# A change to a kernel

A Trainium2 kernel in raw Bass. Each change is traced through the code before it is run; then its result is given, and at the end why.

## The inputs

From the reference program:

~~~python
kernel_name = 'mk_adaln_ffn_d2_seqx_r4_870a35'
~~~

The reference program's inputs, by name, type and shape:

~~~text
x: float32 [4, 512, 512]
fside_BxSxS_0: float32 [4, 512, 512]
cond_512: float32 [4, 128]
L0_cond_w: float32 [512]
L0_cond_u: float32 [512]
L0_ffn_gate_w: float32 [16, 512]
L0_ffn_w1: float32 [16, 352, 512]
L0_ffn_w2: float32 [16, 512, 352]
L0_ffn_w3: float32 [16, 352, 512]
L0_ffn_sw1: float32 [704, 512]
L0_ffn_sw2: float32 [512, 704]
L0_ffn_sw3: float32 [704, 512]
L1_cond_w: float32 [512]
L1_cond_u: float32 [512]
L1_ffn_w1: float32 [2048, 512]
L1_ffn_b1: float32 [2048]
L1_ffn_ln_g: float32 [2048]
L1_ffn_ln_b: float32 [2048]
L1_ffn_w2: float32 [512, 2048]
L1_ffn_b2: float32 [512]
~~~

## The kernel

This version passes the check below. Parts that the changes do not touch are left out, as marked.

~~~python
from contextlib import ExitStack
import concourse.bass as bass
from concourse import mybir
P = 128
# ... lines 5 to 10 stand in the diff
AX_X = mybir.AxisListType.X
B, T, C = 4, 512, 512
CK = C // P
TT = T // P
NT = B * TT
E, TOPK = 16, 2
F = 352
FT = 3
SF = 704
SFT = 6
INNER = 2048
IK = INNER // P
NBLK = (B * T * TOPK + E * (P - 1)) // P
SLOTS = NBLK * P
PIECE = 1024
NPIECE = C * INNER // P // PIECE
# ... lines 27 to 32 stand in the diff
def f32(ap):
    return ap.bitcast(F32)
def build(nc, xT, kT, x, cond, wu, gate, sw13, sw2, w13, w2, wp, b1, lng, lnb, b2, out,
          xslots, yslots, yshared):
    with ExitStack() as ctx:
        base = nc.sbuf_base
        base += -base % 64
        top = [base]
        def region(nbytes):
            at = top[0]
            top[0] += nbytes + (-nbytes % 32)
            return at
# ... lines 45 to 51 stand in the diff
        def place(offset, tensors):
            got = []
            for name, shape, dt in tensors:
                got.append(at(name, shape, dt, offset))
                offset += size(shape, dt) + (-size(shape, dt) % 64)
            return got, offset
        def keep(name, shape, dt):
            return at(name, shape, dt, region(size(shape, dt)))
        ident = keep("ident", [P, P], F32)
# ... lines 61 to 72 left out
        wscale = keep("wscale", [P, 2], F32)
        winv = keep("winv", [P, 2, NPIECE], F32)
        A = region(2 * 4 * (2 * CK * SF + SFT * C))
        Bx = region(2 * 2 * CK * T * 4)
        Ch = region(2 * SFT * T * 4)
        D = region(NT * C * 4)
        W = region(40960)
        Y = region(2 * C * 4)
        assert top[0] <= nc.sbuf_usable_end, (top[0], nc.sbuf_usable_end)
        ratio = at("ratio", [P, B * CK, T], F32, Bx)
        wq = at("wq", [P, NW, PIECE], BF16, W)
        w1q, w2q = wq[:, 0:NPIECE], wq[:, NPIECE:NW]
        y_sb = at("y_sb", [P, 2, C], F32, Y)
        def wait(eng, sem, value):
            if type(value) is not int or value > 0:
                eng.wait_ge(sem, value)
        class Sems:
            def __init__(self, tag):
                self.tag, self.made = tag, {}
            def __getitem__(self, name):
                if name not in self.made:
                    self.made[name] = nc.alloc_semaphore(name=f"{self.tag}_{name}")
                return self.made[name]
        with ExitStack() as st:
# ... lines 97 to 101 left out
            block = st.enter_context(nc.Block())
            @block.sync
            def _(sp):
                sp.dma_start(cond_sb[:], cond).then_inc(s["small_in"], 16)
                sp.dma_start(wu_sb[:], wu).then_inc(s["small_in"], 16)
            @block.gpsimd
            def _(pool):
                pool.memset(ones[:], 1.0).then_inc(s["tables"], 1)
                pool.memset(ident[:], 0.0).then_inc(s["tables"], 1)
                pool.wait_ge(s["tables"], 2)
                pool.affine_select(out=ident[:], in_=ident[:], compare_op=ALU.not_equal, fill=1.0, base=0,
                                   pattern=[[-1, P]], channel_multiplier=1).then_inc(s["tables"], 1)
            @block.tensor
            def _(pe):
                pe.wait_ge(s["small_in"], 32)
                pe.wait_ge(s["tables"], 1)
                pe.matmul(ps_c[:, 0:B], ones[:], cond_sb[:], start=True, stop=True).then_inc(s["cond_sum"], 1)
            @block.scalar
            def _(act):
                act.wait_ge(s["small_in"], 32)
                wv = wu_sb[:].rearrange("p (l k) c -> p l k c", k=2)[:, :, 0, :]
                act.activation(ea[:], wv, ACT.Exp).then_inc(s["exp_w"], 1)
                act.wait_ge(s["exp_w"], 1)
                act.activation(ea[:], ea[:], ACT.Exp, scale=-1.0).then_inc(s["exp_w"], 1)
                act.wait_ge(s["cond_sum"], 1)
                act.activation(tf[:], ps_c[:, 0:B], ACT.Exp, scale=-1.0).then_inc(s["exp_s"], 1)
            @block.vector
            def _(dve):
                dve.wait_ge(s["exp_s"], 1)
                dve.tensor_scalar(tf[:], tf[:], 1.0, None, ALU.add).then_inc(s["tf"], 1)
                dve.wait_ge(s["tf"], 1)
                dve.reciprocal(tf[:], tf[:]).then_inc(s["tf"], 1)
# ... lines 134 to 197 left out
                dve.tensor_tensor(fw[:], fw[:], uv[:, p], ALU.add).then_inc(s["step"], 1)
# ... lines 199 to 211 left out
        with ExitStack() as st:
# ... lines 213 to 249 left out
            ps_t = st.enter_context(nc.psum_tensor("ps_t", [P, TT, P], F32))
            ps_l = st.enter_context(nc.psum_tensor("ps_l", [P, 512], F32))
            ps_u = st.enter_context(nc.psum_tensor("ps_u", [P, 2, 2, T], F32))
            ps_y = st.enter_context(nc.psum_tensor("ps_y", [P, 2, C], F32))
# ... lines 254 to 430 left out
                def step(ins):
                    ins.then_inc(s["route"], 1)
                    done[0] += 1
                    dve.wait_ge(s["route"], done[0])
# ... lines 435 to 440 left out
                    dve.tensor_tensor(probs[:], probs[:], over_experts(top_[:]), ALU.subtract).then_inc(s["centred"], 1)
# ... lines 442 to 574 left out
        with ExitStack() as st:
# ... lines 576 to 599 left out
            ps_h = st.enter_context(nc.psum_tensor("ps_h", [P, 4, P], F32))
            ps_1 = st.enter_context(nc.psum_tensor("ps_1", [P, 512], F32))
            ps_3 = st.enter_context(nc.psum_tensor("ps_3", [P, 512], F32))
            ps_o = st.enter_context(nc.psum_tensor("ps_o", [P, 2, C], F32))
# ... lines 604 to 658 left out
                def store(i, p):
                    sp.wait_ge(s["y_evicted"], i + 1)
                    sp.dma_start(yslots[ds(i * P, P)], y_sb[:, p]).then_inc(s[f"y_out{p}"], 16)
# ... lines 662 to 771 left out
            def _(dve):
# ... lines 773 to 801 left out
                    dve.tensor_tensor_scan(o, d, i_, 0.0, ALU.mult, ALU.add).then_inc(s["step"], 1)
# ... lines 803 to 824 left out
                def late(u, p, part):
# ... lines 826 to 837 left out
                        dve.tensor_tensor(fw[:], fw[:], uv[:], ALU.add).then_inc(s["step"], 1)
                        dve.wait_ge(s["step"], STEPS * u + 6)
                        dve.tensor_scalar(fw[:, 1], fw[:, 1], 1e-8, None, ALU.max).then_inc(s["step"], 1)
                    if part == 2:
                        dve.wait_ge(s["step"], STEPS * u + 7)
                        dve.reciprocal(fw[:, 1], fw[:, 1]).then_inc(s["step"], 1)
# ... lines 844 to 857 left out
                dve.memset(hid[:, F:FT * P], 0.0).then_inc(s["up_done"], 1)
                dve.memset(hid[:, 0:F], 0.0).then_inc(s["down_done"], 1)
# ... lines 860 to 868 left out
            def _(pe):
                def turn_x(i, p):
                    pe.wait_ge(s[f"rows_in{p}"], 8 * (i - p) + 16)
                    if not is_first(i):
                        pe.wait_ge(s["a_lo"], i)
                    for c in range(CK):
                        last = pe.transpose(ps_x[:, c], rows_in[:, p, c * P:(c + 1) * P], ident[:])
                    last.then_inc(s["x_turned"], 1)
                def turn_h(i):
# ... lines 878 to 880 left out
                    for f in range(FT):
                        last = pe.transpose(ps_h[:, f], hid[:, f * P:(f + 1) * P], ident[:])
                    last.then_inc(s["h_turned"], 1)
                def up(i, p, n):
                    pe.wait_ge(s["a_lo"], i + 1)
                    for c in range(CK):
                        pe.wait_ge(*lo_count(n, c))
                        for w, ps in enumerate((ps_1, ps_3)):
                            hi, lo = (buffer(v, n, c)[:, w * F:(w + 1) * F] for v in (wuh, wul))
                            for k, (l_, r_) in enumerate(((ah, hi), (ah, lo), (al, hi))):
                                last = pe.matmul(ps[:, 0:F], l_[:, p, c], r_, start=(c == 0 and k == 0),
                                                 stop=(c == CK - 1 and k == 2))
                    last.then_inc(s["up_done"], 1)
                def down(i, p, n):
                    pe.wait_ge(s["b_lo"], i + 1)
                    pe.wait_ge(s["pool_lo"], NG * n + NG)
                    if type(i) is not int or i >= 2:
                        pe.wait_ge(s["y_evicted"], i - 1)
                    for f in range(FT):
                        r = rows(f)
                        hi, lo = (buffer(v, n, f)[0:r] for v in (wdh, wdl))
                        for k, (l_, r_) in enumerate(((bh, hi), (bh, lo), (bl, hi))):
                            last = pe.matmul(ps_o[:, p], l_[0:r, f], r_, start=(f == 0 and k == 0),
                                             stop=(f == FT - 1 and k == 2))
                    last.then_inc(s["down_done"], 1)
                def turn_of(i):
                    return pe.value_load(turn[0:1, ds(i)], min_val=0, max_val=E - 1)
                def body(i, p, u, part):
# ... lines 909 to 914 left out
                        turn_h(i - 1)
                    up(i, p, n)
                    if not is_first(i):
                        down(i - 1, 1 - p, n_before)
                pe.wait_ge(s["up_done"], 1)
                turn_x(0, 0)
# ... lines 921 to 1283 stand in the diff
        return np.asarray(inputs[name])
    def by_channel(v):
        return v.reshape(B, T, CK, P).transpose(0, 2, 3, 1)
    def column(v):
        return v.reshape(CK, P).T
    def up_weights(w1, w3):
        return np.concatenate([w1, w3], axis=-2).swapaxes(-1, -2).reshape(*w1.shape[:-2], CK, P, -1)
    arrays = {
# ... lines 1292 to 1304 left out
        "b1": a("L1_ffn_b1").reshape(1, INNER),
        "lng": a("L1_ffn_ln_g").reshape(1, INNER),
        "lnb": a("L1_ffn_ln_b").reshape(1, INNER),
        "b2": a("L1_ffn_b2").reshape(1, C),
# ... lines 1309 to 1319 left out
    args.append(nc.dram_tensor("yshared", (NT, P, C), F32, kind="Internal").ap())
# ... lines 1321 to 1323 left out
~~~

## The check

Each version is built for the chip and then run in the instruction-level simulator with its race detector on. The run must end, and the outputs must be finite and agree with the reference within bounds. A version can fail by a data race, a semaphore race, a deadlock, NaN or inf, wrong values, a read of memory that it has not written, or a refusal by the build. The simulator fills memory that was never written with NaN and refuses most reads of bytes that still belong to an earlier tile.

## Change 1, to the kernel above

~~~diff
--- before.py
+++ after.py
@@ -5,6 +5,7 @@
 F32 = mybir.dt.float32
 F32R = mybir.dt.float32r
 BF16 = mybir.dt.bfloat16
+F16 = mybir.dt.float16
 I32 = mybir.dt.int32
 ALU = mybir.AluOpType
 ACT = mybir.ActivationFunctionType
@@ -27,6 +28,8 @@
 NW = 2 * NPIECE
 ROUND = 12582912.0
 EPS = 1e-5
+ROUND16 = 1536.0
+TINY = 1e-5 * EPS ** 0.5
 BR = P
 def ds(i, n=1):
     return bass.ds(i, n)
@@ -45,7 +48,7 @@
         def at(name, shape, dt, offset):
             return nc.alloc_sbuf_tensor_at(name, shape, dt, offset=offset)
         def size(shape, dt):
-            n = 2 if dt == BF16 else 4
+            n = 2 if dt in (BF16, F16) else 4
             for s in shape[1:]:
                 n *= s
             return n
@@ -921,363 +924,320 @@
                 every_block(pe, body)
                 turn_h(NBLK - 1)
                 down(NBLK - 1, (NBLK - 1) % 2, turn_of(NBLK - 1))
-        (x1, z1), end = place(A, [("x1", [P, NT, C], F32), ("z1", [P, NT, C], F32)])
-        assert end <= Bx
-        (alpha, quant1, ssq, amax1, half, minus1, consts, halfalpha, ident_b), _ = place(Y, [
-            ("alpha", [P, NT], F32), ("quant1", [P, NT], F32), ("ssq", [P, NT], F32),
-            ("amax1", [P, NT], F32), ("half", [P, NT], F32), ("minus1", [P, NT], F32),
-            ("consts", [P, 6], F32), ("halfalpha", [P, NT], F32), ("ident_b", [P, P], BF16)])
-        big, end = place(Bx, [
-            ("lng_sb", [P, INNER], F32), ("lnb_sb", [P, INNER], F32), ("b2_sb", [P, C], F32),
-            ("pre", [P, INNER], F32), ("hid5", [P, 2, INNER], F32),
-            ("moved", [P, INNER], F32), ("junk", [P, INNER], BF16), ("hq", [P, INNER], BF16),
-            ("hqT", [P, IK, P], BF16), ("moved1", [P, C], F32), ("xq", [P, C], BF16),
-            ("xqT", [P, 2, CK, P], BF16), ("out_sb", [P, 2, C], F32), ("arow", [BR, 2, P], F32R),
-            ("arows", [BR, NT, P], F32R), ("brow", [BR, INNER], F32R)])
-        lng_sb, lnb_sb, b2_sb, pre, hid5, moved, junk, hq, hqT, moved1, xq, xqT, out_sb, arow, arows, brow = big
-        assert end <= W, (end, W)
         with ExitStack() as st:
-            s = Sems("g")
-            (ya, yb, ysh, xin, sig), end = place(Ch, [
-                ("ya", [P, 2, C], F32), ("yb", [P, 2, C], F32), ("ysh", [P, 2, C], F32),
-                ("xin", [P, 2, C], F32), ("sig", [P, 2, C], F32)])
-            assert end <= D
-            (square, inv, rstd1, ia, ia_hi, winv1, acols), end = place(D, [
-                ("square", [P, C], F32), ("inv", [P, NT], F32), ("rstd1", [P, NT], F32), ("ia", [P, NT], F32),
-                ("ia_hi", [P, NT], F32R), ("winv1", [P, 1], F32), ("acols", [P, NT, BR], F32)])
-            assert end <= Bx + (W - Bx) - 4 * (NT * P + INNER), "free of arows and brow"
-            braw = at("braw", [BR, INNER], F32, W + 32768)
-            ps_r = st.enter_context(nc.psum_tensor("ps_r4", [P, 2, CK, P], F32))
-            ps_a = st.enter_context(nc.psum_tensor("ps_a", [BR, NT, P], F32))
-            PARTS = (slice(0, NT - 4), slice(NT - 4, NT))
+            s = Sems("f")
+            RING, LEAD = 4, 5
+            groups = [(t, t + 2) for t in range(0, NT, 2)]
+            group_of = {t: g for g, v in enumerate(groups) for t in range(*v)}
+            STATS = 6
+            (x1, hid5, pre, lng_sb, hq), end = place(A, [
+                ("x1", [P, NT, C], F32), ("hid5", [P, 2, INNER], F32), ("pre", [P, INNER], F32),
+                ("lng_sb", [P, INNER], F32), ("hq", [P, INNER], F16)])
+            assert end <= Bx
+            (lnb_sb, ya, yb, z1, brow, hqT, junk, sig), end = place(Ch, [
+                ("lnb_sb", [P, INNER], F32), ("ya", [P, RING, C], F32), ("yb", [P, RING, C], F32),
+                ("z1", [P, RING, C], F32), ("brow", [BR, INNER], F32R), ("hqT", [P, IK, P], BF16),
+                ("junk", [P, 2, INNER], BF16), ("sig", [P, 2, C], F32)])
+            assert end <= W
+            (out_sb, xqT, xq, ident_h, wh, half), end = place(W + 32768, [
+                ("out_sb", [P, 2, C], F32), ("xqT", [P, 2, CK, P], BF16), ("xq", [P, C], F16),
+                ("ident_h", [P, P], F16), ("wh", [P, 1], F32), ("half", [P, NT], F32)])
+            assert end <= Y
+            (acols, arow, junk1), end = place(Y, [
+                ("acols", [P, RING, BR], F32R), ("arow", [BR, 2, P], F32R), ("junk1", [P, C], BF16)])
+            assert end <= top[0]
+            names = ("ssq", "ms1", "rstd1", "amax1", "m1", "quant1", "halfalpha", "ia", "gsum", "negmu", "vsum", "msv",
+                     "rstd", "amax2", "m2", "quant2", "hsum", "ms2", "r2", "beta")
+            stats_, end = place(top[0], [(n, [P, NT], F32) for n in names])
+            assert end <= nc.sbuf_usable_end
+            (ssq, ms1, rstd1, amax1, m1, quant1, halfalpha, ia, gsum, negmu, vsum, msv,
+             rstd, amax2, m2, quant2, hsum, ms2, r2, beta) = stats_
+            braw = at("braw", [BR, INNER], F32, A + 4 * (NT * C + 2 * INNER))
+            ps_i = st.enter_context(nc.psum_tensor("ps_i", [P, INNER], F32))
+            ps_k = st.enter_context(nc.psum_tensor("ps_k", [P, IK // 2, P], F16))
+            ps_z = st.enter_context(nc.psum_tensor("ps_z", [P, C], F32))
+            ps_r = st.enter_context(nc.psum_tensor("ps_rt", [P, CK, P], F32))
+            ps_m = st.enter_context(nc.psum_tensor("ps_m", [P, 512], F32))
+            ps_a = ps_m[:, 0:P]
+            ps_q = ps_m[:, 2 * P:4 * P].bitcast(F16).rearrange("p (c n) -> p c n", c=CK)
             block = st.enter_context(nc.Block())
+            FIRST, LAST = -LEAD - 2, NT + 1
+            def there(t):
+                return 0 <= t < NT
+            def nth(t):
+                return t // RING + 1
+            def col(v, t):
+                return v[:, t:t + 1]
+            def steps(step):
+                for t in range(FIRST, LAST + 1):
+                    step(t)
             @block.sync
             def _(sp):
-                for t in range(NT):
-                    p = t % 2
-                    if t >= 2:
-                        sp.wait_ge(s[f"x_and_shared{p}"], t // 2)
-                    if t == 4:
-                        sp.wait_ge(s["filled"], 2)
-                        for r in (0, 32, 64):
-                            sp.dma_start(braw[r:r + 1], b1).then_inc(s["b_in"], 16)
-                    sp.dma_start(ysh[:, p], yshared[t]).then_inc(s[f"rows_in{p}"], 16)
-                    sp.dma_start(xin[:, p], x[t]).then_inc(s[f"rows_in{p}"], 16)
+                def base(t):
+                    if t >= RING:
+                        sp.wait_ge(s["summed"], 2 * (t - RING + 1))
+                    sp.dma_start(x1[:, t], yshared[t]).then_inc(s[f"base_in{t % RING}"], 16)
+                def store(t):
+                    sp.wait_ge(s["out_ready"], t + 1)
+                    sp.dma_start(out[t], out_sb[:, t % 2]).then_inc(s[f"out{t % 2}"], 16)
+                for t in range(RING):
+                    base(t)
+                sp.dma_start(lng_sb[:], lng.to_broadcast([P, INNER])).then_inc(s["rows_in"], 16)
+                sp.dma_start(lnb_sb[:], lnb.to_broadcast([P, INNER])).then_inc(s["rows_in"], 16)
+                sp.wait_ge(s["filled"], 1)
+                for r in (0, 32, 64):
+                    sp.dma_start(braw[r:r + 1], b1).then_inc(s["b_in"], 16)
+                for t in range(FIRST, LAST + 1):
+                    if there(t - 2):
+                        store(t - 2)
+                    if t + LEAD + RING >= RING and there(t + LEAD + RING):
+                        base(t + LEAD + RING)
+                for p in range(2):
+                    sp.wait_ge(s[f"out{p}"], 16 * NT // 2)
             @block.gpsimd
             def _(pool):
-                for t in range(NT):
-                    p = t % 2
-                    if t >= 2:
-                        pool.wait_ge(s["summed"], 2 * (t - 1))
+                def gather(t):
+                    p = t % RING
+                    wait(pool, s["summed"], 2 * (t - RING + 1))
                     for k, dst in enumerate((ya, yb)):
                         pool.indirect_dma_start(dst[:, p], None, yslots, bass.IndirectOffsetOnAxis(
                             ap=slot[:, k, t:t + 1], axis=0)).then_inc(s[f"gathered{p}"], 16)
-                    if p == 0:
-                        pool.wait_ge(s["rows_in0"], 32 * (t // 2 + 1))
-                        pool.tensor_tensor(x1[:, t], xin[:, 0], ysh[:, 0], ALU.add).then_inc(s["x_and_shared0"], 1)
-                    if t == 1:
+                    pool.wait_ge(s[f"base_in{p}"], 16 * nth(t))
+                    pool.dma_start(x1[:, t], x[t], accum_op=ALU.add).then_inc(s[f"gathered{p}"], 16)
+                def add_b2(t):
+                    pool.wait_ge(s["sigx"], t + 1)
+                    wait(pool, s["out_ready"], t - 1)
+                    pool.dma_start(x1[:, t], b2.to_broadcast([P, C]), accum_op=ALU.add).then_inc(s[f"b2_added{t % 2}"], 16)
+                def step(t):
+                    if there(t - 1):
+                        pool.wait_ge(s["sq"], 2 * t)
+                        pool.tensor_tensor(col(r2, t - 1), col(ms2, t - 1), half[:, 0:1], ALU.pow).then_inc(s["r2"], 1)
+                    if there(t):
+                        pool.wait_ge(s["mid"], 4 * t + 4)
+                        pool.tensor_tensor(col(rstd, t), col(msv, t), half[:, 0:1], ALU.pow).then_inc(s["rstd"], 1)
+                    if there(t + LEAD + 2):
+                        gather(t + LEAD + 2)
+                    if t == FIRST:
+                        pool.memset(braw[:], 0.0).then_inc(s["filled"], 1)
+                        pool.memset(f32(acols[:]), 0.0).then_inc(s["filled"], 1)
                         pool.memset(half[:], -0.5).then_inc(s["filled"], 1)
-                        pool.memset(braw[:], 0.0).then_inc(s["filled"], 1)
-                    if t == 2:
-                        pool.memset(acols[:], 0.0).then_inc(s["filled"], 1)
-                    if t == 3:
-                        pool.tensor_copy(ident_b[:], ident[:]).then_inc(s["filled"], 1)
-                pool.wait_ge(s["filled"], 1)
-                for n, v in enumerate(PARTS):
-                    pool.wait_ge(s["mean_square"], n + 1)
-                    pool.tensor_tensor(rstd1[:, v], ssq[:, v], half[:, v], ALU.pow).then_inc(s["rstd"], 1)
-            @block.tensor
-            def _(pe):
-                for t in range(NT):
-                    wait(pe, s["mixed"], t - 1)
-                    for c in range(CK):
-                        last = pe.transpose(ps_r[:, t % 2, c], ratio[:, CK * (t // TT) + c, (t % TT) * P:(t % TT + 1) * P], ident[:])
-                    last.then_inc(s["ratio_turned"], 1)
-                for n, v in enumerate(PARTS):
-                    pe.wait_ge(s["acols"], 3 * n + 3)
-                    for t in range(v.start, v.stop):
-                        last = pe.transpose(ps_a[:, t], acols[:, t], ident[:])
-                    last.then_inc(s["a_turned"], 1)
+                    if t == FIRST + 1:
+                        pool.tensor_copy(ident_h[:], ident[:]).then_inc(s["filled"], 1)
+                        pool.wait_ge(s["filled"], 4)
+                    g = t + LEAD - 1
+                    if there(g) and g % 2:
+                        v = slice(*groups[group_of[g]])
+                        pool.wait_ge(s["ms1"], group_of[g] + 1)
+                        pool.tensor_tensor(rstd1[:, v], ms1[:, v], half[:, v], ALU.pow).then_inc(s["rstd1"], 1)
+                    if there(t):
+                        add_b2(t)
+                steps(step)
             @block.scalar
             def _(act):
-                for t in range(NT):
-                    p = t % 2
-                    act.wait_ge(s["summed"], 2 * t + 2)
-                    wait(act, s["mixed"], t - 1)
-                    act.activation(sig[:, p], x1[:, t], ACT.Sigmoid).then_inc(s["sigmoid"], 1)
-                    if t == 8:
+                def turned_half(t, h):
+                    act.wait_ge(s["h_turned"], 2 * t + h + 1)
+                    wait(act, s["down_done"], t)
+                    n = IK // 2
+                    act.activation(hqT[:, h * n:(h + 1) * n], ps_k[:], ACT.Copy, bias=-ROUND16).then_inc(s["hqT"], 1)
+                def step(t):
+                    if t == FIRST + 1:
                         act.wait_ge(s["b_in"], 48)
-                        act.activation(brow[:], braw[:], ACT.Copy).then_inc(s["brow"], 1)
-                    if t:
-                        act.wait_ge(s["mixed"], t)
-                        wait(act, s["squared"], t - 1)
-                        act.activation(square[:], z1[:, t - 1], ACT.Square, accum_out=ssq[:, t - 1:t]).then_inc(s["squared"], 1)
-                act.wait_ge(s["mixed"], NT)
-                act.wait_ge(s["squared"], NT - 1)
-                act.activation(square[:], z1[:, NT - 1], ACT.Square, accum_out=ssq[:, NT - 1:NT]).then_inc(s["squared"], 1)
-                for n, v in enumerate(PARTS):
-                    act.wait_ge(s["a_turned"], n + 1)
-                    act.activation(arows[:, v], ps_a[:, v], ACT.Copy).then_inc(s["arows"], 1)
+                        act.activation(brow[:], braw[:], ACT.Copy, scale=0.5).then_inc(s["brow"], 1)
+                    if there(t):
+                        p = t % 2
+                        act.wait_ge(s["up_done"], t + 1)
+                        wait(act, s["hq"], t - 1)
+                        wait(act, s["sq"], 2 * t - 3)
+                        act.activation(hid5[:, p], ps_i[:], ACT.Tanh, scale=col(halfalpha, t)).then_inc(s["tanh"], 1)
+                    if there(t - 1):
+                        act.wait_ge(s["normed"], t)
+                        act.activation(junk[:, 1], hid5[:, (t - 1) % 2], ACT.Square, accum_out=col(hsum, t - 1)).then_inc(s["sq"], 1)
+                        act.wait_ge(s["sq"], 2 * t - 1)
+                        act.activation(col(ms2, t - 1), col(hsum, t - 1), ACT.Copy, bias=EPS, scale=1.0 / INNER).then_inc(s["sq"], 1)
+                    if there(t):
+                        act.wait_ge(s["silu2"], t + 1)
+                        act.activation(hid5[:, p], pre[:], ACT.Gelu, scale=col(halfalpha, t), accum_out=col(gsum, t)).then_inc(s["mid"], 1)
+                        act.wait_ge(s["mid"], 4 * t + 1)
+                        act.activation(col(negmu, t), col(gsum, t), ACT.Copy, scale=-1.0 / INNER).then_inc(s["mid"], 1)
+                        act.wait_ge(s["mid"], 4 * t + 2)
+                        act.activation(junk[:, 0], hid5[:, p], ACT.Square, bias=col(negmu, t), accum_out=col(vsum, t)).then_inc(s["mid"], 1)
+                        act.wait_ge(s["mid"], 4 * t + 3)
+                        act.activation(col(msv, t), col(vsum, t), ACT.Copy, bias=EPS, scale=1.0 / INNER).then_inc(s["mid"], 1)
+                    if there(t - 1):
+                        turned_half(t - 1, 0)
+                    g = t + LEAD - 1
+                    if there(g):
+                        act.wait_ge(s["z1"], 2 * g + 1)
+                        wait(act, s["sq1"], g)
+                        act.activation(junk1[:], z1[:, g % RING], ACT.Square, scale=0.5, accum_out=col(ssq, g)).then_inc(s["sq1"], 1)
+                        if g % 2:
+                            v = slice(*groups[group_of[g]])
+                            act.wait_ge(s["sq1"], g + 1)
+                            act.activation(ms1[:, v], ssq[:, v], ACT.Copy, bias=EPS, scale=1.0 / C).then_inc(s["ms1"], 1)
+                    if there(t + 2):
+                        act.wait_ge(s["stat"], STATS * group_of[t + 2] + 2)
+                        wait(act, s["x_turned"], t + 2)
+                        act.activation(xq[:], z1[:, (t + 2) % RING], ACT.Copy, bias=ROUND16, scale=col(quant1, t + 2)).then_inc(s["xq"], 1)
+                    if there(t + LEAD):
+                        act.wait_ge(s["summed"], 2 * (t + LEAD) + 2)
+                        wait(act, s["z1"], 2 * (t + LEAD) - 3)
+                        act.activation(sig[:, (t + LEAD) % 2], x1[:, t + LEAD], ACT.Tanh, scale=0.5).then_inc(s["sigx"], 1)
+                    if there(t - 1):
+                        turned_half(t - 1, 1)
+                    if there(t + 2):
+                        act.wait_ge(s["x_turned"], t + 3)
+                        wait(act, s["up_done"], t + 1)
+                        act.activation(xqT[:, t % 2], ps_q, ACT.Copy, bias=-ROUND16).then_inc(s["xqT"], 1)
+                        act.activation(arow[:, t % 2], ps_a, ACT.Copy).then_inc(s["xqT"], 1)
+                steps(step)
             @block.vector
             def _(dve):
-                def mix(t):
-                    dve.wait_ge(s["sigmoid"], t + 1)
-                    dve.wait_ge(s["ratio_turned"], t + 1)
-                    dve.tensor_tensor(z1[:, t], sig[:, t % 2], ps_r[:, t % 2].rearrange("p c n -> p (c n)"), ALU.mult).then_inc(s["mixed"], 1)
-                    dve.wait_ge(s["mixed"], t + 1)
-                    dve.tensor_reduce(amax1[:, t:t + 1], z1[:, t], AX_X, ALU.max, apply_absolute_value=True).then_inc(s["amax"], 1)
-                def mean_square(n):
-                    v = PARTS[n]
-                    dve.wait_ge(s["squared"], v.stop)
-                    dve.tensor_scalar(ssq[:, v], ssq[:, v], 1.0 / C, EPS, ALU.mult, ALU.add).then_inc(s["mean_square"], 1)
-                def stats(n):
-                    v = PARTS[n]
-                    dve.wait_ge(s["rstd"], n + 1)
-                    dve.wait_ge(s["amax"], v.stop)
-                    dve.tensor_tensor(amax1[:, v], amax1[:, v], rstd1[:, v], ALU.mult).then_inc(s["stat"], 1)
-                    dve.wait_ge(s["stat"], 6 * n + 1)
-                    dve.tensor_scalar(amax1[:, v], amax1[:, v], 1e-5, None, ALU.max).then_inc(s["stat"], 1)
-                    dve.wait_ge(s["stat"], 6 * n + 2)
-                    dve.reciprocal(inv[:, v], amax1[:, v]).then_inc(s["stat"], 1)
-                    dve.tensor_scalar(alpha[:, v], amax1[:, v], wscale[:, 0:1], 1.0 / 127.0, ALU.mult, ALU.mult).then_inc(s["stat"], 1)
-                    if n == 0:
-                        dve.reciprocal(winv1[:], wscale[:, 0:1]).then_inc(s["winv1"], 1)
-                        dve.wait_ge(s["winv1"], 1)
-                    dve.wait_ge(s["stat"], 6 * n + 3)
-                    dve.tensor_scalar(ia[:, v], inv[:, v], winv1[:], 127.0, ALU.mult, ALU.mult).then_inc(s["ia"], 1)
-                    dve.wait_ge(s["ia"], 2 * n + 1)
-                    dve.tensor_copy(ia_hi[:, v], ia[:, v]).then_inc(s["ia"], 1)
-                    dve.wait_ge(s["ia"], 2 * n + 2)
-                    dve.wait_ge(s["filled"], 3)
-                    dve.tensor_copy(acols[:, v, 0], f32(ia_hi[:, v])).then_inc(s["acols"], 1)
-                    dve.tensor_tensor(acols[:, v, 32], ia[:, v], f32(ia_hi[:, v]), ALU.subtract).then_inc(s["acols"], 1)
-                    dve.tensor_copy(acols[:, v, 64], f32(ia_hi[:, v])).then_inc(s["acols"], 1)
-                    dve.wait_ge(s["stat"], 6 * n + 4)
-                    dve.tensor_scalar(halfalpha[:, v], alpha[:, v], 0.5, None, ALU.mult).then_inc(s["stat"], 1)
-                    dve.scalar_tensor_tensor(out=quant1[:, v], in0=inv[:, v], scalar=127.0, in1=rstd1[:, v],
-                                             op0=ALU.mult, op1=ALU.mult).then_inc(s["stat"], 1)
-                for t in range(NT):
-                    p = t % 2
-                    if p:
-                        dve.wait_ge(s["rows_in1"], 32 * (t // 2 + 1))
-                        dve.tensor_tensor(x1[:, t], xin[:, 1], ysh[:, 1], ALU.add).then_inc(s["x_and_shared1"], 1)
-                    dve.wait_ge(s[f"x_and_shared{p}"], t // 2 + 1)
-                    dve.wait_ge(s[f"gathered{p}"], 32 * (t // 2 + 1))
+                def combine(t):
+                    p = t % RING
+                    dve.wait_ge(s[f"gathered{p}"], 48 * nth(t))
                     for k, rows_ in enumerate((ya, yb)):
                         wait(dve, s["summed"], 2 * t + k)
                         dve.scalar_tensor_tensor(out=x1[:, t], in0=rows_[:, p], scalar=weight[:, k, t:t + 1], in1=x1[:, t],
                                                  op0=ALU.mult, op1=ALU.add).then_inc(s["summed"], 1)
-                    if t:
-                        mix(t - 1)
-                    if t == NT - 2:
-                        mean_square(0)
-                    if t == NT - 4:
+                def mix(t):
+                    dve.wait_ge(s["sigx"], t + 1)
+                    dve.wait_ge(s["ratio_turned"], t + 1)
+                    wait(dve, s["xq"], t - RING + 1)
+                    wait(dve, s["sq1"], t - RING + 1)
+                    dve.scalar_tensor_tensor(out=z1[:, t % RING], in0=sig[:, t % 2], scalar=1.0,
+                                             in1=ps_r[:].rearrange("p c n -> p (c n)"),
+                                             op0=ALU.add, op1=ALU.mult).then_inc(s["z1"], 1)
+                    dve.wait_ge(s["z1"], 2 * t + 1)
+                    dve.tensor_reduce(col(amax1, t), z1[:, t % RING], AX_X, ALU.max, apply_absolute_value=True).then_inc(s["z1"], 1)
+                def stats(g):
+                    a, b = groups[g]
+                    v, q = slice(a, b), slice(a % RING, a % RING + b - a)
+                    dve.wait_ge(s["z1"], 2 * b)
+                    dve.tensor_scalar(m1[:, v], amax1[:, v], 1.0 / 127.0, 2.0 * TINY / 127.0, ALU.mult, ALU.max).then_inc(s["stat"], 1)
+                    dve.wait_ge(s["stat"], STATS * g + 1)
+                    dve.reciprocal(quant1[:, v], m1[:, v]).then_inc(s["stat"], 1)
+                    dve.wait_ge(s["rstd1"], g + 1)
+                    if g == 0:
+                        dve.wait_ge(s["wh"], 1)
+                    dve.scalar_tensor_tensor(out=halfalpha[:, v], in0=m1[:, v], scalar=wh[:, 0:1], in1=rstd1[:, v],
+                                             op0=ALU.mult, op1=ALU.mult).then_inc(s["stat"], 1)
+                    dve.wait_ge(s["stat"], STATS * g + 3)
+                    dve.reciprocal(ia[:, v], halfalpha[:, v]).then_inc(s["stat"], 1)
+                    dve.wait_ge(s["stat"], STATS * g + 4)
+                    wait(dve, s["x_turned"], b - RING)
+                    if g == 0:
+                        dve.wait_ge(s["filled"], 4)
+                    dve.tensor_copy(acols[:, q, 0:65:64], ia[:, v].unsqueeze(2).to_broadcast([P, b - a, 2])).then_inc(s["stat"], 1)
+                    dve.wait_ge(s["stat"], STATS * g + 5)
+                    dve.tensor_tensor(f32(acols[:, q, 32]), ia[:, v], f32(acols[:, q, 0]), ALU.subtract).then_inc(s["stat"], 1)
+                def step(t):
+                    p = t % 2
+                    if t == FIRST:
+                        dve.tensor_scalar(wh[:], wscale[:, 0:1], 0.25, None, ALU.mult).then_inc(s["wh"], 1)
+                    if t == FIRST + 2:
                         dve.wait_ge(s["brow"], 1)
-                        dve.tensor_tensor(brow[64:65], braw[64:65], f32(brow[64:65]), ALU.subtract).then_inc(s["brow_lo"], 1)
-                mix(NT - 1)
-                mean_square(1)
-                stats(0)
-                stats(1)
-        with ExitStack() as st:
-            s = Sems("f")
-            (gsum, negmu, vsum, rstd, hsum, r2, amax2, m2, inv2, quant2, beta, factor), end = place(W + 32768, [
-                (n, [P, 2], F32) for n in ("gsum", "negmu", "vsum", "rstd", "hsum", "r2", "amax2", "m2", "inv2",
-                                            "quant2", "beta", "factor")])
-            ps_q = st.enter_context(nc.psum_tensor("ps_q", [P, CK, P], BF16))
-            ps_i = st.enter_context(nc.psum_tensor("ps_i", [P, INNER], F32))
-            ps_k = st.enter_context(nc.psum_tensor("ps_k", [P, 2, IK // 2, P], BF16))
-            ps_z = st.enter_context(nc.psum_tensor("ps_z", [P, C], F32))
-            block = st.enter_context(nc.Block())
-            FIRST, LAST = -2, NT + 2
-            def there(t):
-                return type(t) is not int or 0 <= t < NT
-            def every_step(eng, step):
-                for t in range(FIRST, 4):
-                    step(t, t % 2)
-                with eng.Fori(2, NT // 2 - 1) as j:
-                    step(2 * j, 0)
-                    step(2 * j + 1, 1)
-                for t in range(NT - 2, LAST + 1):
-                    step(t, t % 2)
-            @block.sync
-            def _(sp):
-                for dst, src, n in ((lng_sb, lng, INNER), (lnb_sb, lnb, INNER), (b2_sb, b2, C)):
-                    sp.dma_start(dst[:], src.to_broadcast([P, n])).then_inc(s["rows_in"], 16)
-                def store(t, p):
-                    sp.wait_ge(s["out_ready"], t + 1)
-                    sp.dma_start(out[ds(t)].rearrange("a p n -> p (a n)"), out_sb[:, p]).then_inc(s[f"out{p}"], 16)
-                with sp.Fori(0, NT // 2) as j:
-                    store(2 * j, 0)
-                    store(2 * j + 1, 1)
-                for p in range(2):
-                    sp.wait_ge(s[f"out{p}"], 16 * NT // 2)
-            @block.gpsimd
-            def _(pool):
-                def tiny(out_, a, b, op, name):
-                    pool.tensor_tensor(out_, a, b, op).then_inc(s[name], 1)
-                def const(n):
-                    return consts[:, n:n + 1]
-                def after_square(t, p):
-                    def col(v):
-                        return v[:, p:p + 1]
-                    pool.wait_ge(s["hsq"], t + 1)
-                    tiny(col(hsum), col(hsum), const(1), ALU.mult, "tiny_h")
-                    pool.wait_ge(s["tiny_h"], 3 * t + 1)
-                    tiny(col(hsum), col(hsum), const(2), ALU.add, "tiny_h")
-                    pool.wait_ge(s["tiny_h"], 3 * t + 2)
-                    tiny(col(r2), col(hsum), half[:, 0:1], ALU.pow, "r2")
-                    pool.wait_ge(s["peak"], t + 1)
-                    tiny(col(inv2), col(m2), minus1[:, 0:1], ALU.pow, "tiny_h")
-                    wait(pool, s["out_ready"], t - 1)
-                    tiny(col(beta), col(m2), const(3), ALU.mult, "beta")
-                    pool.wait_ge(s["tiny_h"], 3 * t + 3)
-                    tiny(col(inv2), col(inv2), const(4), ALU.mult, "inv2")
-                    pool.wait_ge(s["inv2"], t + 1)
-                    tiny(col(quant2), col(r2), col(inv2), ALU.mult, "quant2")
-                def after_variance(t, p):
-                    def col(v):
-                        return v[:, p:p + 1]
-                    pool.wait_ge(s["var"], t + 1)
-                    tiny(col(vsum), col(vsum), const(1), ALU.mult, "tiny_v")
-                    pool.wait_ge(s["tiny_v"], 2 * t + 1)
-                    tiny(col(vsum), col(vsum), const(2), ALU.add, "tiny_v")
-                    pool.wait_ge(s["tiny_v"], 2 * t + 2)
-                    tiny(col(rstd), col(vsum), half[:, 0:1], ALU.pow, "rstd")
-                def step(t, p):
-                    if there(t - 1):
-                        after_square(t - 1, 1 - p)
-                    if there(t):
-                        if type(t) is int and t == 0:
-                            pool.wait_ge(s["rows_in"], 48)
-                        x_ = x1[:, ds(t)].rearrange("p a n -> p (a n)")
-                        pool.tensor_tensor(x_, x_, b2_sb[:], ALU.add).then_inc(s["x_bias"], 1)
-                        after_variance(t, p)
-                pool.memset(minus1[:], -1.0).then_inc(s["consts"], 1)
-                for n, value in ((1, 1.0 / INNER), (2, EPS), (4, 127.0)):
-                    pool.memset(const(n), value).then_inc(s["consts"], 1)
-                pool.tensor_scalar(const(3), wscale[:, 1:2], 1.0 / 127.0, None, ALU.mult).then_inc(s["consts"], 1)
-                pool.wait_ge(s["consts"], 5)
-                every_step(pool, step)
-            @block.scalar
-            def _(act):
-                def step(t, p):
-                    if there(t):
-                        act.wait_ge(s["up_done"], t + 1)
-                        wait(act, s["moved"], t - 1)
-                        act.wait_ge(s["factor"], t + 1)
-                        act.activation(hid5[:, p], ps_i[:], ACT.Tanh, scale=factor[:, p:p + 1]).then_inc(s["tanh"], 1)
-                    if there(t - 2):
-                        act.wait_ge(s["h_turned"], t - 1)
-                        wait(act, s["down_done"], t - 2)
-                        act.activation(hqT[:], ps_k[:].rearrange("p a k n -> p (a k) n"), ACT.Copy).then_inc(s["hqT"], 1)
-                    if there(t - 1):
-                        act.wait_ge(s["normed"], t)
-                        act.wait_ge(s["var"], t)
-                        act.activation(junk[:], hid5[:, 1 - p], ACT.Square, accum_out=hsum[:, 1 - p:2 - p]).then_inc(s["hsq"], 1)
-                    if there(t):
-                        act.wait_ge(s["silu2"], t + 1)
-                        act.activation(hid5[:, p], pre[:], ACT.Gelu, scale=factor[:, p:p + 1], accum_out=gsum[:, p:p + 1]).then_inc(s["gelu"], 1)
-                    if there(t):
-                        act.wait_ge(s["gelu"], t + 1)
-                        act.activation(negmu[:, p:p + 1], gsum[:, p:p + 1], ACT.Copy, scale=-1.0 / INNER).then_inc(s["negmu"], 1)
-                        act.wait_ge(s["negmu"], t + 1)
-                        wait(act, s["hsq"], t)
-                        act.activation(junk[:], hid5[:, p], ACT.Square, bias=negmu[:, p:p + 1], accum_out=vsum[:, p:p + 1]).then_inc(s["var"], 1)
-                    if there(t + 1):
-                        act.activation(factor[:, 1 - p:2 - p], halfalpha[:, ds(t + 1)], ACT.Copy).then_inc(s["factor"], 1)
-                    if there(t - 1):
-                        act.wait_ge(s["quant2"], t)
-                        wait(act, s["hq"], t - 1)
-                        act.activation(moved[:], hid5[:, 1 - p], ACT.Copy, bias=ROUND, scale=quant2[:, 1 - p:2 - p]).then_inc(s["moved"], 1)
-                    if there(t + 2):
-                        wait(act, s["xq"], t + 2)
-                        act.activation(moved1[:], z1[:, ds(t + 2)].rearrange("p a n -> p (a n)"), ACT.Copy, bias=ROUND,
-                                       scale=quant1[:, ds(t + 2)]).then_inc(s["moved1"], 1)
-                        act.activation(arow[:, p], f32(arows[:, ds(t + 2)].rearrange("r a n -> r (a n)")), ACT.Copy).then_inc(s["arow"], 1)
-                every_step(act, step)
-            @block.vector
-            def _(dve):
-                def step(t, p):
-                    if there(t - 1):
-                        dve.wait_ge(s["rstd"], t)
-                        dve.wait_ge(s["centred"], t)
-                        dve.scalar_tensor_tensor(out=hid5[:, 1 - p], in0=hid5[:, 1 - p], scalar=rstd[:, 1 - p:2 - p], in1=lnb_sb[:],
-                                                 op0=ALU.mult, op1=ALU.add).then_inc(s["normed"], 1)
+                        dve.scalar_tensor_tensor(out=brow[64:65], in0=braw[64:65], scalar=0.5, in1=f32(brow[64:65]),
+                                                 op0=ALU.mult, op1=ALU.subtract).then_inc(s["brow_lo"], 1)
                     if there(t):
                         dve.wait_ge(s["tanh"], t + 1)
-                        wait(dve, s["gelu"], t)
+                        wait(dve, s["normed"], t)
+                        wait(dve, s["mid"], 4 * t - 3)
                         dve.scalar_tensor_tensor(out=pre[:], in0=hid5[:, p], scalar=1.0, in1=ps_i[:],
                                                  op0=ALU.add, op1=ALU.mult).then_inc(s["silu2"], 1)
-                    if there(t + 1):
-                        dve.wait_ge(s["x_turned"], t + 2)
-                        wait(dve, s["up_done"], t)
-                        dve.tensor_copy(xqT[:, 1 - p], ps_q[:]).then_inc(s["xqT"], 1)
-                    if there(t - 1):
-                        dve.wait_ge(s["normed"], t)
-                        dve.tensor_reduce(amax2[:, 1 - p:2 - p], hid5[:, 1 - p], AX_X, ALU.max, apply_absolute_value=True).then_inc(s["amax"], 1)
-                    if there(t - 3):
-                        q = 1 - p
-                        wait(dve, s[f"out{q}"], 8 * (t - 3 - q))
-                        dve.wait_ge(s["beta"], t - 2)
-                        dve.wait_ge(s["x_bias"], t - 2)
-                        dve.wait_ge(s["down_done"], t - 2)
-                        dve.scalar_tensor_tensor(out=out_sb[:, q], in0=ps_z[:], scalar=beta[:, q:q + 1],
-                                                 in1=x1[:, ds(t - 3)].rearrange("p a n -> p (a n)"),
+                    if there(t + LEAD - 1):
+                        mix(t + LEAD - 1)
+                    if there(t - 2):
+                        o = t - 2
+                        dve.wait_ge(s["down_done"], o + 1)
+                        dve.wait_ge(s["beta"], o + 1)
+                        dve.wait_ge(s[f"b2_added{p}"], 16 * (o // 2 + 1))
+                        wait(dve, s[f"out{p}"], 16 * (o // 2))
+                        dve.scalar_tensor_tensor(out=out_sb[:, p], in0=ps_z[:], scalar=col(beta, o), in1=x1[:, o],
                                                  op0=ALU.mult, op1=ALU.add).then_inc(s["out_ready"], 1)
+                    if there(t):
+                        if t == 0:
+                            dve.wait_ge(s["rows_in"], 32)
+                        dve.wait_ge(s["mid"], 4 * t + 2)
+                        dve.scalar_tensor_tensor(out=pre[:], in0=hid5[:, p], scalar=col(negmu, t), in1=lng_sb[:],
+                                                 op0=ALU.add, op1=ALU.mult).then_inc(s["centred"], 1)
+                    if there(t + LEAD):
+                        combine(t + LEAD)
                     if there(t - 1):
                         dve.wait_ge(s["r2"], t)
-                        dve.wait_ge(s["amax"], t)
-                        dve.tensor_scalar(m2[:, 1 - p:2 - p], amax2[:, 1 - p:2 - p], r2[:, 1 - p:2 - p], 1e-5,
-                                          ALU.mult, ALU.max).then_inc(s["peak"], 1)
+                        dve.tensor_scalar(col(beta, t - 1), col(m2, t - 1), col(r2, t - 1), wscale[:, 1:2],
+                                          ALU.mult, ALU.mult).then_inc(s["beta"], 1)
                     if there(t):
-                        if type(t) is int and t == 0:
-                            dve.wait_ge(s["rows_in"], 48)
-                        dve.wait_ge(s["var"], t + 1)
-                        dve.scalar_tensor_tensor(out=hid5[:, p], in0=hid5[:, p], scalar=negmu[:, p:p + 1], in1=lng_sb[:],
-                                                 op0=ALU.add, op1=ALU.mult).then_inc(s["centred"], 1)
-                    if there(t - 1):
-                        dve.wait_ge(s["moved"], t)
-                        wait(dve, s["h_turned"], t - 1)
-                        dve.tensor_scalar(hq[:], moved[:], ROUND, None, ALU.subtract).then_inc(s["hq"], 1)
-                    if there(t + 2):
-                        dve.wait_ge(s["moved1"], t + 3)
-                        wait(dve, s["x_turned"], t + 2)
-                        dve.tensor_scalar(xq[:], moved1[:], ROUND, None, ALU.subtract).then_inc(s["xq"], 1)
-                every_step(dve, step)
+                        dve.wait_ge(s["centred"], t + 1)
+                        dve.wait_ge(s["rstd"], t + 1)
+                        dve.scalar_tensor_tensor(out=hid5[:, p], in0=pre[:], scalar=col(rstd, t), in1=lnb_sb[:],
+                                                 op0=ALU.mult, op1=ALU.add).then_inc(s["normed"], 1)
+                        dve.wait_ge(s["normed"], t + 1)
+                        dve.tensor_reduce(col(amax2, t), hid5[:, p], AX_X, ALU.max, apply_absolute_value=True).then_inc(s["tail"], 1)
+                        dve.wait_ge(s["tail"], 3 * t + 1)
+                        dve.tensor_scalar(col(m2, t), col(amax2, t), 1.0 / 127.0, TINY / 127.0, ALU.mult, ALU.max).then_inc(s["tail"], 1)
+                        dve.wait_ge(s["tail"], 3 * t + 2)
+                        dve.reciprocal(col(quant2, t), col(m2, t)).then_inc(s["tail"], 1)
+                        dve.wait_ge(s["tail"], 3 * t + 3)
+                        wait(dve, s["h_turned"], 2 * t)
+                        dve.tensor_scalar(hq[:], hid5[:, p], col(quant2, t), ROUND16, ALU.mult, ALU.add).then_inc(s["hq"], 1)
+                    g = t + LEAD - 1
+                    if there(g) and g % 2:
+                        stats(group_of[g])
+                steps(step)
             @block.tensor
             def _(pe):
-                def step(t, p):
+                def up(t):
+                    pe.wait_ge(s["xqT"], 2 * t + 1)
+                    wait(pe, s["silu2"], t)
+                    if t == 0:
+                        pe.wait_ge(s["brow_lo"], 1)
+                    for n in range(INNER // C):
+                        for c in range(CK):
+                            pe.matmul(ps_i[:, n * C:(n + 1) * C], xqT[:, t % 2, c],
+                                      w1q[:, 2 * c + n // 2, (n % 2) * C:(n % 2 + 1) * C], start=c == 0, stop=False)
+                    pe.wait_ge(s["xqT"], 2 * t + 2)
+                    for n in range(INNER // C):
+                        last = pe.matmul(ps_i[:, n * C:(n + 1) * C], arow[:, t % 2], brow[:, n * C:(n + 1) * C],
+                                         start=False, stop=True)
+                    last.then_inc(s["up_done"], 1)
+                def turn_half(t, h):
+                    n = IK // 2
+                    for k in range(n):
+                        last = pe.transpose(ps_k[:, k], hq[:, (h * n + k) * P:(h * n + k + 1) * P], ident_h[:])
+                    last.then_inc(s["h_turned"], 1)
+                def step(t):
+                    if there(t - 1):
+                        pe.wait_ge(s["hq"], t)
+                        wait(pe, s["hqT"], 2 * t - 2)
+                        turn_half(t - 1, 0)
                     if there(t + 1):
-                        pe.wait_ge(s["xqT"], t + 2)
-                        wait(pe, s["silu2"], t + 1)
-                        pe.wait_ge(s["arow"], t + 2)
-                        for n in range(INNER // C):
-                            for c in range(CK):
-                                last = pe.matmul(ps_i[:, n * C:(n + 1) * C], xqT[:, 1 - p, c],
-                                                 w1q[:, 2 * c + n // 2, (n % 2) * C:(n % 2 + 1) * C], start=c == 0, stop=False)
-                            last = pe.matmul(ps_i[:, n * C:(n + 1) * C], arow[:, 1 - p], brow[:, n * C:(n + 1) * C],
-                                             start=False, stop=True)
-                        last.then_inc(s["up_done"], 1)
-                    if there(t - 2):
-                        pe.wait_ge(s["hqT"], t - 1)
-                        wait(pe, s["out_ready"], t - 2)
+                        up(t + 1)
+                    if there(t - 1):
+                        pe.wait_ge(s["hqT"], 2 * t - 1)
+                        turn_half(t - 1, 1)
+                    if there(t + LEAD):
+                        wait(pe, s["z1"], 2 * (t + LEAD) - 1)
+                        for c in range(CK):
+                            u, m = CK * ((t + LEAD) // TT) + c, (t + LEAD) % TT
+                            last = pe.transpose(ps_r[:, c], ratio[:, u, m * P:(m + 1) * P], ident[:])
+                        last.then_inc(s["ratio_turned"], 1)
+                    if there(t + 2):
+                        pe.wait_ge(s["xq"], t + 3)
+                        pe.wait_ge(s["stat"], STATS * (group_of[t + 2] + 1))
+                        wait(pe, s["xqT"], 2 * t + 4)
+                        if t + 2 == 0:
+                            pe.wait_ge(s["filled"], 4)
+                        for c in range(CK):
+                            pe.transpose(ps_q[:, c], xq[:, c * P:(c + 1) * P], ident_h[:])
+                        pe.transpose(ps_a, f32(acols[:, (t + 2) % RING]), ident[:]).then_inc(s["x_turned"], 1)
+                    if there(t - 1):
+                        pe.wait_ge(s["hqT"], 2 * t)
+                        wait(pe, s["out_ready"], t - 1)
                         for k in range(IK):
                             last = pe.matmul(ps_z[:], hqT[:, k], w2q[:, k // 2, (k % 2) * C:(k % 2 + 1) * C],
                                              start=k == 0, stop=k == IK - 1)
                         last.then_inc(s["down_done"], 1)
-                    if there(t - 1):
-                        pe.wait_ge(s["hq"], t)
-                        wait(pe, s["hqT"], t - 1)
-                        for k in range(IK):
-                            last = pe.transpose(ps_k[:, k // 8, k % 8], hq[:, k * P:(k + 1) * P], ident_b[:])
-                        last.then_inc(s["h_turned"], 1)
-                    if there(t + 2):
-                        pe.wait_ge(s["xq"], t + 3)
-                        wait(pe, s["xqT"], t + 2)
-                        for c in range(CK):
-                            last = pe.transpose(ps_q[:, c], xq[:, c * P:(c + 1) * P], ident_b[:])
-                        last.then_inc(s["x_turned"], 1)
-                every_step(pe, step)
+                steps(step)
 def laid_out(inputs):
     import numpy as np
     def a(name):
~~~

### Trace

1. Hunks in order.
 - Header: `F16`, `ROUND16 = 1536.0`, `TINY`; `size` returns 2 bytes for F16.
 - The two final blocks ("g", then "f") become one block "f". It has new layouts in A, Ch+D, the tail of W, Y and past `top[0]`, five PSUM tensors, and steps unrolled from FIRST = -7 to LAST = 17.
 - sync: `base`, row loads, `store`. gpsimd: gathers, two accumulating DMAs, pow.
 - scalar: tanh, gelu, squares, copies with a bias. vector: combine, mix, stats, tail. tensor: up, half turns, ratio and x turns, down.

2. SBUF bytes per partition.
 - A is 8·(5632+3072) = 69632. Its tenants are 32768+16384+8192+8192+4096 = 69632, an exact fit.
 - Ch+D is 24576+32768 = 57344. Its tenants are five of 8192, then 4096+8192+4096 = 57344, also exact.
 - The tail of W is 8192; tenants 4096+2048+1024+256+64+64 = 7552.
 - Y is 4096; tenants 2048+1024+1024.
 - The twenty stats take 1280 beyond `top[0]`. The kept tensors are left out, so that total cannot be formed. The regions alone are 204800 of about 212992.
 - `ratio` in Bx and `wq` in the first 32768 of W stay untouched.

3. `braw` lies at A+49152, which is `pre`. Can `pre` be written while `braw` is still read? The first write is silu2(0), after `tanh`, after up(0), which holds `pe.wait_ge(s["brow_lo"], 1)`. That count follows both readers of `braw`.

4. PSUM. ps_i has 4 banks; ps_k (8·128·2 = 2048 bytes), ps_z, ps_r and ps_m have one each: eight in all. ps_q and ps_a share ps_m's bank. The transposes here do not accumulate, and each clear touches bits and not data, per the Trainium skill's PSUM page. Could PE write that bank while ScalarE reads it? PE's `wait(pe, s["xqT"], 2 * t + 4)` covers both copies of tile t+1, so no. The fp16 transposes have fp16 input, identity and output, unit step and even runs.

5. The x1 chain, tile 0.
 - sync loads yshared[0] and base_in0 reaches 16. Pool at t = -7 gathers into ya and yb, waits base_in0 ≥ 16, then adds x[0] by an accumulating DMA. The Trainium skill's DMA page ties accumulation to the GpSimd queue and asks for a wait on the earlier DMA's semaphore; both are kept.
 - combine(0) waits gathered0 ≥ 48, the full count of three DMAs. Tile 4 on the same semaphore is issued only after summed ≥ 2, so no partial count can satisfy the wait.
 - add_b2(0) waits sigx ≥ 1, after the reader of x1 and, through it, combine. Eviction waits b2_added0 ≥ 16. add_b2(2) waits out_ready ≥ 1, so that semaphore is not ambiguous either.

6. base(4) is issued by sync at t = -5 after summed ≥ 2; gather(4) is at Pool t = -3. For t = 2, sync does store(0), then base(11); combine(11) is in DVE step 6. The last base is 15 at t = 6. No starvation.

7. Counts.
 - stat: six increments per group (m1, quant1, halfalpha, ia, two acols), STATS = 6.
 - mid: four per tile; sq: two; tail: three; xqT: two; h_turned and hqT: two each. The waits match these, for example `act.wait_ge(s["sq"], 2 * t - 1)` for tile t-1.
 - Each of these counters is raised by one engine; the ScalarE, VectorE and GpSimdE queues are strict FIFO.

8. Ring reuse.
 - mix(4) overwrites z1 slot 0 after xq ≥ 1 and sq1 ≥ 1.
 - stats(2), tiles 4 and 5, waits x_turned ≥ 2, so slots 0 and 1 of acols are turned.
 - arow and xqT for tile t+2 wait up_done ≥ t+1.
 - sig slot: z1 ≥ 2T-3 is mix(T-2).
 - ps_r: PE waits z1 ≥ 2T-1, which is mix(T-1).

9. hid5 and pre.
 - tanh(t) waits hq ≥ t-1 and sq ≥ 2t-3, the last readers of tile t-2.
 - silu2(t) waits normed ≥ t and mid ≥ 4t-3, so pre's readers for tile t-1 are done.
 - centred(t) waits mid ≥ 4t+2, past gelu's read of pre.
 - normed(t) rewrites hid5 after rstd ≥ t+1, which needs mid 4t+4, past the variance square.
 - hq waits h_turned ≥ 2t. junk and junk1 are each guarded by a self-wait.

10. Is there a cycle in a middle step, t = 5?
 - PE turns half 0 of tile 4 (hq 5, DVE step 4), does up(6) after silu2 ≥ 6, then half 1 after hqT ≥ 9.
 - ScalarE gives hqT 9 after mid(5), which needs only silu2(5) from up(5) of PE step 4.
 - PE turns ratio tile 10 after mix(9). Mix(9) needs sigx tile 9 and ratio_turned 10, both of step 4.
 - x turn of tile 7 needs xq 8 and stat of group 3, which DVE did in step 3. The down of tile 4 waits out_ready 4, DVE's eviction of tile 3 in step 5, needing down_done 4 from PE step 4.
 - DVE hq(5) waits h_turned 10, PE's half 1. rstd(5) comes from Pool, which needs only r2(4) and mid 24. Stats (t odd) wait rstd1 from Pool, which waits ms1, after mix(9). Every edge runs earlier in the step or to a previous step.

11. Start and end.
 - t = -6 brow, -5 combine(0) and brow_lo, -4 mix(0), -3 stats(0), -2 xq(0) and x turn, -1 up(0).
 - `half` and `ident_h` are written at -7 and -6; Pool, DVE and PE wait filled ≥ 4 before use.
 - Step 16 does down(15), step 17 evicts and stores tile 15; sync then waits 128 on each out semaphore.

12. Unwritten bytes? acols is zeroed whole before columns 0, 32 and 64; braw is zeroed before its three rows load. ps_a then fills all 128 rows of arow.

13. Values.
 - z1 is now twice the old, since tanh(x/2)+1 = 2·sigmoid. quant1 = 127/amax cancels the factor; the square takes scale 0.5; halfalpha = m1·0.25·w·rstd1 equals the old half alpha. ia = 2/alpha meets brow at half b1.
 - fp16 around 1536 has spacing one, so values within ±127 round to integers, and the -1536 copy into bf16 is exact. beta = amax2/127·r2·w as before. The changed floor matters only for degenerate rows.

14. Operands. Pool touches SBUF only; DVE takes at most one PSUM tensor per instruction; start partitions agree, also in `brow[64:65]`. F32R matmul operands are written as F32R by ScalarE or VectorE. Whether the builder accepts `unsqueeze(2).to_broadcast` and `accum_op` on a plain DMA cannot be settled from the printed lines; both read as ordinary uses.

15. No fault is found. The riskiest new access is the accumulating DMA onto x1 while other engines use that tile; `pool.wait_ge(s["sigx"], t + 1)` and the b2_added wait before eviction close it. The forecast is that the version passes, with the remaining risk in the unseen space total and the builder's rules.

Verdict before the run: it passes the check (chance of passing: 83 in 100).

### Result

The version passed the check. It also gave the right result on a Trainium2 chip.

## Why change 1 passed

A near version deadlocked:

~~~text
DeadlockException: Deadlock detected!
simulate(): machine quiescent with 7 timeline(s) still parked — deadlock:
  Core 0: DVE waits for SP, SP waits for DVE.
  The program has branches, so an instruction said to be still to come may never run.
  Core 0: DVE is stuck at I-12148 (TensorScalarPtr, kernel.py:1154): f_out0 (Sem206) is 0 and must be >= 16. SP I-11026 (DMACopy, kernel.py:982) would add 16, but comes 3 instructions after I-11020, where SP is stuck; 7 more instructions would add to it.
[cut]
~~~

From that version to this one:

~~~diff
--- before.py
+++ after.py
@@ -988,8 +988,9 @@
                 for r in (0, 32, 64):
                     sp.dma_start(braw[r:r + 1], b1).then_inc(s["b_in"], 16)
-                for t in range(RING, NT):
-                    base(t)
-                for t in range(NT):
-                    store(t)
+                for t in range(FIRST, LAST + 1):
+                    if there(t - 2):
+                        store(t - 2)
+                    if t + LEAD + RING >= RING and there(t + LEAD + RING):
+                        base(t + LEAD + RING)
                 for p in range(2):
                     sp.wait_ge(s[f"out{p}"], 16 * NT // 2)
~~~

The tightest place is the sync queue, which issues in order and carries both the x1 loads and the output stores. On DVE, the eviction of tile o waits `wait(dve, s[f"out{p}"], 16 * (o // 2))`, and `combine` comes later in the same step. A load needs `sp.wait_ge(s["summed"], 2 * (t - RING + 1))`.

In the near version all twelve remaining loads precede `store(0)`. DVE step 4 evicts tile 2 and needs out0 at 16, and the first instruction in the sync queue that adds to it is `store(0)`. By then `combine(8)` has run and summed is 18. `base(12)` passes at 18, but `base(13)` needs 20, from `combine(9)`, which stands behind the parked eviction.

The message says exactly this: DVE parked on f_out0 (0, must be 16), its supplier 3 instructions after the place where SP is stuck. That fits `base(13)`, `base(14)`, `base(15)`, then `store(0)`; the identity of I-11020 is inferred from the count.

The passing loop issues `store(t - 2)` before `base(t + 9)`. `store(0)` goes out at t = 2 and `base(13)` at t = 4, so out0 is supplied first. `combine(13)` is DVE step 8, late enough. The rule, that an in-order queue must not place a store behind a load that depends on it, follows from the code and the message.

The trace in hindsight. The forecast was right. Step 6 decided it: sync does `store(0)`, then `base(11)` at t = 2, and the last load is 15 at t = 6; these recount correctly. But its close, "No starvation", never follows DVE's wait on `out{p}`, and the cycle walk in step 10 has no sync edge, so the one edge that deadlocked the near version was not closed explicitly. Step 15 named the accumulating DMA as the riskiest access instead; the near run shows the sync order as a real one. The result settles step 14's doubt over `unsqueeze(2).to_broadcast` and `accum_op`, and the space total that step 2 could not form: the build took them and the chip gave the right result. Step 2's total rested on left-out lines.

To carry over. When one in-order queue carries both ring loads and output stores, find the first load whose wait needs a combine that stands behind an eviction, and check that the store which frees that eviction's buffer is issued before it.
